# A change to a kernel

A Trainium2 kernel in Tile for eight cores. Each change is traced through the code before it is run; then its result is given, and at the end why.

## The inputs

From the reference program:

~~~python
kernel_name = 'mk_xattn_ffn_d2_seqx_r4_faa24a'
~~~

The reference program's inputs, by name, type and shape, before any split over the cores:

~~~text
x: bfloat16 [4, 512, 512]
ctx_512: bfloat16 [4, 512, 128]
L0_xattn_W_k: bfloat16 [128, 128]
L0_xattn_b_k: bfloat16 [128]
L0_xattn_ln_gamma: bfloat16 [512]
L0_xattn_ln_beta: bfloat16 [512]
L0_ffn_router_w: bfloat16 [16, 512]
L0_ffn_e_bias: bfloat16 [16]
L0_ffn_gate_up_proj: bfloat16 [16, 384, 512]
L0_ffn_down_proj: bfloat16 [16, 512, 192]
L0_ffn_shared_gate_w: bfloat16 [192, 512]
L0_ffn_shared_up_w: bfloat16 [192, 512]
L0_ffn_shared_down_w: bfloat16 [512, 192]
L1_xattn_Wq: bfloat16 [512, 512]
L1_xattn_Wkv_expand: bfloat16 [1024, 128]
L1_xattn_Wout: bfloat16 [512, 512]
L1_ffn_W1: bfloat16 [2048, 512]
L1_ffn_W2: bfloat16 [512, 2048]
~~~

## The kernel

This version passes the check below.

~~~python
import concourse.bass as bass
from concourse import mybir
F32 = mybir.dt.float32
BF = mybir.dt.bfloat16
I16 = mybir.dt.int16
ALU = mybir.AluOpType
ACTF = mybir.ActivationFunctionType
AX = mybir.AxisListType
ENG = mybir.EngineType
P = 128
F, L = 1, 0
def input_shard_spec():
    return {
        "x": (("core_a", "core_b"), None, None),
        "ctx_512": (("core_a", "core_b"), None, None),
    }
def kernel(tc, ins, outs):
    nc = tc.nc
    out = outs[0][:, :, :]
    x_d = ins["x"][:, :, :]
    ctx_d = ins["ctx_512"][:, :, :]
    pid = nc.partition_id()
    par = pid % 2
    from contextlib import ExitStack
    with ExitStack() as st:
        W = st.enter_context(tc.sbuf_pool(name="w", bufs=1))
        WB = st.enter_context(tc.sbuf_pool(name="wb", bufs=1))
        S = st.enter_context(tc.sbuf_pool(name="s", bufs=2))
        R3 = st.enter_context(tc.sbuf_pool(name="r3", bufs=3))
        PS = st.enter_context(tc.psum_pool(name="ps", bufs=5))
        PA = st.enter_context(tc.psum_pool(name="pa", bufs=3))
        st.enter_context(tc.manual_schedule())
        def mm_ps(shape, dt=F32):
            return PS.tile(shape, dt, name="mm", tag="mm")
        def dmaT(dst, src):
            return nc.sync.dma_start_transpose(out=dst, in_=src)
        ctxn = W.tile([P, 4, P], BF, name="ctxn")
        nc.sync.dma_start(out=ctxn[:], in_=ctx_d[0].rearrange("(t p) k -> p t k", p=P))
        Wkn = W.tile([P, P], BF, name="Wkn")
        nc.sync.dma_start(out=Wkn[:], in_=ins["L0_xattn_W_k"][:, :])
        nat = WB.tile([P, 3, 1024], BF, name="nat", tag="guT", bufs=7)
        sgn = nat[0:96, 1, :].rearrange("p (t k) -> p t k", k=512)
        nc.sync.dma_start(out=sgn, in_=ins["L0_ffn_shared_gate_w"][:, :].rearrange("(t p) k -> p t k", p=96))
        sun = nat[0:96, 2, :].rearrange("p (t k) -> p t k", k=512)
        nc.sync.dma_start(out=sun, in_=ins["L0_ffn_shared_up_w"][:, :].rearrange("(t p) k -> p t k", p=96))
        sdn = W.tile([P, 4, 192], BF, name="sdn")
        nc.sync.dma_start(out=sdn[:], in_=ins["L0_ffn_shared_down_w"][:, :].rearrange("(p t) k -> p t k", p=P))
        rn = W.tile([16, 512], BF, name="rn")
        nc.sync.dma_start(out=rn[:], in_=ins["L0_ffn_router_w"][:, :])
        x_bf = W.tile([P, 2, 512], BF, name="x_bf")
        xv = x_d.rearrange("b (s i h) d -> i (b h) s d", s=2, h=2)
        for s in (F, L):
            nc.scalar.dma_start(out=x_bf[:, s, :], in_=xv[:, bass.ds(par, 1), s, :].rearrange("i o d -> i (o d)"))
        Wkvn = nat[:, 0, :].rearrange("p (t k) -> p t k", k=P)
        nc.scalar.dma_start(out=Wkvn, in_=ins["L1_xattn_Wkv_expand"][:, :].rearrange("(p t) k -> p t k", p=P))
        warm = W.tile([P, 1], F32, name="warm")
        nc.vector.memset(warm[:], 0.0)
        warm2 = W.tile([P, 1], F32, name="warm2")
        nc.scalar.activation(out=warm2[:], in_=warm[:], func=ACTF.Exp)
        ident = W.tile([P, P], BF, name="ident")
        nc.gpsimd.memset(ident[:], 1.0)
        nc.gpsimd.affine_select(out=ident[:], in_=ident[:], compare_op=ALU.is_equal, fill=0.0, base=0,
                                pattern=[[-1, P]], channel_multiplier=1)
        g_row = W.tile([P, 512], BF, name="g_row")
        b_row = W.tile([P, 512], BF, name="b_row")
        nc.gpsimd.dma_start(out=g_row[:], in_=ins["L0_xattn_ln_gamma"][:].unsqueeze(0).to_broadcast([P, 512]))
        nc.gpsimd.dma_start(out=b_row[:], in_=ins["L0_xattn_ln_beta"][:].unsqueeze(0).to_broadcast([P, 512]))
        eb_bf = W.tile([P, 16], BF, name="eb_bf")
        nc.gpsimd.dma_start(out=eb_bf[:], in_=ins["L0_ffn_e_bias"][:].unsqueeze(0).to_broadcast([P, 16]))
        gu_d = ins["L0_ffn_gate_up_proj"][:, :, :]
        dn_d = ins["L0_ffn_down_proj"][:, :, :].rearrange("e h i -> (e h) i")
        guT, dT, dR = [], [], []
        for p in range(8):
            g = WB.tile([P, 4, 768], BF, name="guT", tag="guT", bufs=7)
            dmaT(g[:], gu_d[2 * p : 2 * p + 2].rearrange("e r k -> (e r) k"))
            guT.append(g)
            if p % 2 == 0:
                rows = dn_d[1024 * p : 1024 * p + 2048]
                dd = WB.tile([P, 2, 2048], BF, name="dT", tag="dT", bufs=4)
                dmaT(dd[:, 0:1, :], rows[:, 0:128])
                dmaT(dd[:, 1:2, :], rows[:, 64:192])
                for k in range(2):
                    dT.append(dd[:, 0, 1024 * k : 1024 * k + 1024])
                    dR.append(dd[:, 1, 1024 * k : 1024 * k + 1024])
        WqT = W.tile([P, 4, 512], BF, name="WqT")
        dmaT(WqT[:], ins["L1_xattn_Wq"][:, :])
        WoT = W.tile([P, 4, 512], BF, name="WoT")
        dmaT(WoT[:], ins["L1_xattn_Wout"][:, :])
        W1T = W.tile([P, 4, 2048], BF, name="W1T")
        dmaT(W1T[:, :, 0:1024], ins["L1_ffn_W1"][0:1024, :])
        dmaT(W1T[:, :, 1024:2048], ins["L1_ffn_W1"][1024:2048, :])
        W2P = []
        def load_w2(k):
            n = min(6, 16 - 6 * k)
            t = WB.tile([P, 6, 512], BF, name="W2p", tag="guT", bufs=7)
            dmaT(t[:, 0:n, :], ins["L1_ffn_W2"][:, 768 * k : 768 * k + 128 * n])
            W2P.append(t)
        mhalf = W.tile([P, 1], F32, name="mhalf")
        nc.gpsimd.memset(mhalf[:], -0.5)
        one = W.tile([P, 1], BF, name="one")
        nc.gpsimd.memset(one[:], 1.0)
        wm = W.tile([P, 260], F32, name="wm")
        nc.gpsimd.memset(wm[:], 0.0)
        nc.gpsimd.affine_select(out=wm[:], in_=wm[:], compare_op=ALU.is_ge, fill=1e30, base=1,
                                pattern=[[-1, 260]], channel_multiplier=2)
        mask = W.tile([P, 512], F32, name="mask")
        nc.gpsimd.memset(mask[:, 0:256], 0.0)
        V = W.tile([P, 4, 16, 33], BF, name="V")
        nc.vector.memset(V[:], 1.0)
        def rpow(dst, src):
            nc.gpsimd.tensor_tensor(out=dst, in0=src, in1=mhalf[:], op=ALU.pow)
        def ln_stats(src, nm, mul):
            bs = S.tile([P, 6], F32, name="bs", tag=nm + "bs")
            nc.vector.bn_stats(out=bs[:], in_=src)
            mv = S.tile([P, 2], F32, name="mv", tag=nm + "mv")
            nc.vector.bn_aggr(out=mv[:], in_=bs[:])
            ve = S.tile([P, 1], F32, name="ve", tag=nm + "ve")
            c = 1.0 / (mul * mul)
            nc.vector.tensor_scalar(out=ve[:], in0=mv[:, 1:2], scalar1=c, scalar2=1e-5 * c, op0=ALU.mult, op1=ALU.add)
            rs = S.tile([P, 1], F32, name="rs", tag=nm + "rs")
            rpow(rs[:], ve[:])
            return mv, rs
        def ln_T(src, nm, mul=1.0):
            mv, rs = ln_stats(src, nm, mul)
            xn = S.tile([P, 512], BF, name="xn")
            nc.vector.tensor_scalar(out=xn[:], in0=src, scalar1=mv[:, 0:1], scalar2=rs[:], op0=ALU.subtract, op1=ALU.mult)
            return transp(xn[:], nm)
        def transp(src, nm, eng=None):
            tp = mm_ps([P, 4, P], BF)
            for c in range(4):
                nc.tensor.transpose(tp[:, c, :], src[:, c * P : (c + 1) * P], ident[:])
            dst = S.tile([P, 4, P], BF, name="xT", tag="l2xT" if nm == "l2" else "xT")
            (eng or nc.vector.tensor_copy)(out=dst[:], in_=tp[:])
            return dst
        cwT = W.tile([P, 5, P], BF, name="cwT")
        ctxT = cwT[:, 0:4, :].rearrange("p t j -> p (t j)")
        WkT = cwT[:, 4, :]
        kvc = W.tile([P, 4, P], BF, name="kvc")
        kvcT = W.tile([P, 512], BF, name="kvcT")
        eb_row = W.tile([P, 16], F32, name="eb_row")
        rT = W.tile([P, 4, 16], BF, name="rT")
        def g_kv():
            tp = mm_ps([P, 5, P], BF)
            for t in range(4):
                nc.tensor.transpose(tp[:, t, :], ctxn[:, t, :], ident[:])
            nc.tensor.transpose(tp[:, 4, :], Wkn[:], ident[:])
            ms = mm_ps([P, 1])
            for t in range(4):
                nc.tensor.matmul(ms[:], lhsT=ctxn[:, t, :], rhs=one[:], start=(t == 0), stop=(t == 3))
            nc.vector.tensor_copy(out=cwT[:], in_=tp[:])
            mn = W.tile([P, 1], F32, name="mn")
            nc.vector.tensor_scalar(out=mn[:], in0=ms[:], scalar1=-1.0 / 512, scalar2=None, op0=ALU.mult)
            mhi = W.tile([P, 1], BF, name="mhi")
            nc.vector.tensor_copy(out=mhi[:], in_=mn[:])
            mlo = W.tile([P, 1], BF, name="mlo")
            nc.vector.tensor_tensor(out=mlo[:], in0=mn[:], in1=mhi[:], op=ALU.subtract)
            yield
            kvp = mm_ps([P, 4, P])
            for t in range(4):
                nc.tensor.matmul(kvp[:, t, :], lhsT=cwT[:, t, :], rhs=WkT, start=True, stop=False)
                nc.tensor.matmul(kvp[:, t, :], lhsT=mhi[:].to_broadcast([P, P]), rhs=WkT, start=False, stop=False)
                nc.tensor.matmul(kvp[:, t, :], lhsT=mlo[:].to_broadcast([P, P]), rhs=WkT, start=False, stop=True)
            nc.scalar.copy(out=kvc[:], in_=kvp[:])
            kvtp = mm_ps([P, 512])
            nc.tensor.matmul(kvtp[:], lhsT=WkT, rhs=ctxT, start=True, stop=False)
            nc.tensor.matmul(kvtp[:], lhsT=WkT, rhs=mhi[:].to_broadcast([P, 512]), start=False, stop=False)
            nc.tensor.matmul(kvtp[:], lhsT=WkT, rhs=mlo[:].to_broadcast([P, 512]), start=False, stop=True)
            nc.vector.tensor_copy(out=kvcT[:], in_=kvtp[:])
            yield
        x1, x2, x3, xT2, cwbs, acc = [None] * 2, [None] * 2, [None] * 2, [None] * 2, [None] * 2, [None] * 2
        def xt0(s):
            tp = mm_ps([P, 4, P], BF)
            for c in range(4):
                nc.tensor.transpose(tp[:, c, :], x_bf[:, s, c * P : (c + 1) * P], ident[:])
            t = S.tile([P, 4, P], BF, name="xT")
            nc.vector.tensor_copy(out=t[:], in_=tp[:])
            return t
        ve0 = [None, None]
        def x_var(s):
            bs = S.tile([P, 6], F32, name="bs0")
            nc.vector.bn_stats(out=bs[:], in_=x_bf[:, s, :])
            mv = S.tile([P, 2], F32, name="mv0")
            nc.vector.bn_aggr(out=mv[:], in_=bs[:])
            ve0[s] = S.tile([P, 1], F32, name="ve0")
            nc.vector.tensor_scalar(out=ve0[s][:], in0=mv[:, 1:2], scalar1=512e-6, scalar2=512e-11, op0=ALU.mult, op1=ALU.add)
        def g_head(s, xT):
            op_ = mm_ps([P, P])
            for c in range(4):
                nc.tensor.matmul(op_[:], lhsT=kvc[:, c, :], rhs=xT[:, c, :], start=(c == 0), stop=(c == 3))
            oT = S.tile([P, P], BF, name="oT")
            nc.vector.tensor_scalar(out=oT[:], in0=op_[:], scalar1=-1.0, scalar2=None, op0=ALU.mult)
            z = mm_ps([P, 512])
            nc.tensor.matmul(z[:], lhsT=oT[:], rhs=kvcT[:], start=True, stop=True)
            yield
            junk = S.tile([P, 512], BF, name="junk")
            ssq = S.tile([P, 1], F32, name="ssq")
            nc.scalar.activation(out=junk[:], in_=z[:], func=ACTF.Square, accum_out=ssq[:])
            ve2 = S.tile([P, 1], F32, name="ve2")
            nc.vector.scalar_tensor_tensor(out=ve2[:], in0=ssq[:], scalar=1.0 / 512, in1=ve0[s][:], op0=ALU.mult, op1=ALU.add)
            cf = S.tile([P, 1], F32, name="cf")
            rpow(cf[:], ve2[:])
            yield
            u = S.tile([P, 512], F32, name="u")
            nc.vector.scalar_tensor_tensor(out=u[:], in0=z[:], scalar=cf[:], in1=g_row[:], op0=ALU.mult, op1=ALU.mult)
            mx = S.tile([P, 1], F32, name="mx0")
            nc.vector.tensor_tensor_reduce(out=u[:], in0=u[:], in1=b_row[:], scale=1.0, scalar=3e38, op0=ALU.add, op1=ALU.min, accum_out=mx[:])
            es = S.tile([P, 1], F32, name="es0")
            nc.scalar.activation(out=u[:], in_=u[:], func=ACTF.Exp, bias=mx[:], scale=-1.0, accum_out=es[:])
            yield
            ri = S.tile([P, 1], F32, name="ri0")
            nc.vector.reciprocal(out=ri[:], in_=es[:])
            x1[s] = W.tile([P, 512], F32, name="xr", tag=f"xr{s}", bufs=2)
            nc.vector.scalar_tensor_tensor(out=x1[s][:], in0=u[:], scalar=ri[:], in1=x_bf[:, s, :], op0=ALU.mult, op1=ALU.add)
            mv, rs = ln_stats(x1[s][:], "l2", 1.0)
            yield
            xn = S.tile([P, 512], BF, name="xn")
            nc.vector.tensor_scalar(out=xn[:], in0=x1[s][:], scalar1=mv[:, 0:1], scalar2=rs[:], op0=ALU.subtract, op1=ALU.mult)
            xT2[s] = transp(xn[:], "l2", nc.scalar.copy)
            xnf = S.tile([P, 512], F32, name="xnf", tag="u")
            nc.vector.tensor_scalar(out=xnf[:], in0=x1[s][:], scalar1=mv[:, 0:1], scalar2=rs[:], op0=ALU.subtract, op1=ALU.mult)
            xlo = S.tile([P, 512], BF, name="xlo", tag="junk")
            nc.vector.tensor_tensor(out=xlo[:], in0=xnf[:], in1=xn[:], op=ALU.subtract)
            yield
            xloT = transp(xlo[:], "l2lo", nc.scalar.copy)
            lg = mm_ps([P, 16])
            for c in range(8):
                l = xT2[s] if c < 4 else xloT
                nc.tensor.matmul(lg[:], lhsT=l[:, c % 4, :], rhs=rT[:, c % 4, :], start=(c == 0), stop=(c == 7))
            en = S.tile([P, 16], F32, name="en")
            nc.scalar.activation(out=en[:], in_=lg[:], func=ACTF.Exp, scale=-1.0)
            yield
            nc.vector.tensor_scalar(out=en[:], in0=en[:], scalar1=1.0, scalar2=None, op0=ALU.add)
            sc = S.tile([P, 16], F32, name="sc")
            nc.vector.reciprocal(out=sc[:], in_=en[:])
            sel = S.tile([P, 16], F32, name="sel")
            nc.vector.tensor_tensor(out=sel[:], in0=sc[:], in1=eb_row[:], op=ALU.add)
            m8 = S.tile([P, 8], F32, name="m8")
            nc.vector.max(out=m8[:], in_=sel[:])
            nc.vector.tensor_copy(out=m8[:, 4:8], in_=m8[:, 0:4])
            sel2 = S.tile([P, 16], F32, name="sel2")
            nc.vector.match_replace(out=sel2[:], in_to_replace=m8[:], in_values=sel[:], imm_value=-3e38)
            msk = S.tile([P, 16], F32, name="msk")
            nc.vector.tensor_tensor(out=msk[:], in0=sel2[:], in1=sel[:], op=ALU.not_equal)
            ws = S.tile([P, 16], F32, name="ws")
            wsum = S.tile([P, 1], F32, name="wsum")
            nc.vector.tensor_tensor_reduce(out=ws[:], in0=msk[:], in1=sc[:], scale=1.0, scalar=1e-20, op0=ALU.mult, op1=ALU.add, accum_out=wsum[:])
            wr = S.tile([P, 1], F32, name="wr")
            nc.vector.reciprocal(out=wr[:], in_=wsum[:])
            cwb = S.tile([P, 16], BF, name="cwb")
            nc.vector.tensor_scalar(out=cwb[:], in0=ws[:], scalar1=wr[:], scalar2=0.5, op0=ALU.mult, op1=ALU.mult)
            cwbs[s] = cwb
            yield
        sgT = W.tile([P, 4, 192], BF, name="sgT")
        suT = W.tile([P, 4, 192], BF, name="suT")
        sd0 = W.tile([P, 512], BF, name="sd0")
        sd1 = W.tile([P, 512], BF, name="sd1")
        KT = W.tile([P, 4, 512], BF, name="KT")
        WkvT = W.tile([P, 1024], BF, name="WkvT")
        def g_prep():
            for src, dst in ((sgn, sgT), (sun, suT)):
                tp = mm_ps([P, 4, 192], BF)
                for c in range(4):
                    for t in range(2):
                        nc.tensor.transpose(tp[:, c, 96 * t : 96 * t + 96], src[:, t, c * P : (c + 1) * P], ident[0:96, 0:96])
                nc.scalar.copy(out=dst[:], in_=tp[:])
                yield
            for lo, dst in ((0, sd0), (64, sd1)):
                tp = mm_ps([P, 4, P], BF)
                for t in range(4):
                    nc.tensor.transpose(tp[:, t, :], sdn[:, t, lo : lo + 128], ident[:])
                nc.scalar.copy(out=dst[:].rearrange("p (i t) -> p t i", t=4), in_=tp[:])
                yield
            for k in range(2):
                tp = mm_ps([P, 4, P], BF)
                for t in range(4):
                    nc.tensor.transpose(tp[:, t, :], Wkvn[:, 4 * k + t, :], ident[:])
                nc.scalar.copy(out=WkvT[:].rearrange("p (i t) -> p t i", t=8)[:, 4 * k : 4 * k + 4, :], in_=tp[:])
                yield
            for c in range(4):
                kp = mm_ps([P, 512])
                nc.tensor.matmul(kp[:], lhsT=WkvT[:, c * P : (c + 1) * P], rhs=ctxT, start=True, stop=True)
                nc.scalar.copy(out=KT[:, c, :], in_=kp[:])
                yield
            for kt in range(4):
                vp = mm_ps([P, 16, 32])
                nc.tensor.matmul(vp[:].rearrange("p h d -> p (h d)"), lhsT=cwT[:, kt, :], rhs=WkvT[:, 512:1024], start=True, stop=True)
                nc.scalar.copy(out=V[:, kt, :, 0:32], in_=vp[:])
                yield
        rem = [None] * 8
        def load_rem(p):
            rm = WB.tile([P, 4, 2, P], BF, name="rem", tag="rem", bufs=7)
            gv = guT[p][:].rearrange("k c (e g f) -> k c e g f", e=2, g=2)
            for o in range(2):
                nc.gpsimd.tensor_copy(out=rm[:, :, o, :].rearrange("k c (e f) -> k c e f", e=2), in_=gv[:, :, :, o, 128:192])
            rem[p] = rm
            nc.gpsimd.tensor_copy(out=dR[p][0:64, 512:1024], in_=dR[p][64:128, 0:512])
        def gate_up(s, p):
            n = 2 if p == 8 else 3
            gp = mm_ps([P, n, P])
            up = mm_ps([P, n, P])
            gv = guT[p][:].rearrange("k c (e f) -> k c e f", e=2) if p < 8 else None
            for dst, o in ((gp, 0), (up, 192)):
                for m in range(n):
                    for c in range(4):
                        if p == 8:
                            l = (sgT if o == 0 else suT)[:, c, m * 64 : m * 64 + 128]
                        else:
                            l = gv[:, c, m, o : o + 128] if m < 2 else rem[p][:, c, o // 192, :]
                        nc.tensor.matmul(dst[:, m, :], lhsT=l, rhs=xT2[s][:, c, :], start=(c == 0), stop=(c == 3))
            th = R3.tile([P, 3, P], F32, name="th")
            nc.scalar.activation(out=th[:, 0:n, :], in_=gp[:], func=ACTF.Tanh, scale=0.5)
            guw = R3.tile([P, 3, P], BF, name="guw")
            h = R3.tile([P, 3, P], BF, name="h")
            if p == 8:
                us = R3.tile([P, 2, P], BF, name="us", tag="wt")
                nc.scalar.activation(out=us[:], in_=up[:], func=ACTF.Copy, scale=0.5)
                nc.vector.tensor_tensor(out=guw[:, 0:n, :], in0=us[:], in1=gp[:], op=ALU.mult)
                nc.vector.scalar_tensor_tensor(out=h[:, 0:n, :], in0=th[:, 0:n, :], scalar=1.0, in1=guw[:, 0:n, :], op0=ALU.add, op1=ALU.mult)
            else:
                cp = mm_ps([P, 2, P])
                for m in range(2):
                    nc.tensor.matmul(cp[:, m, :], lhsT=cwbs[s][:, 2 * p + m : 2 * p + m + 1].to_broadcast([P, P]), rhs=ident[:], start=True, stop=True)
                cb = R3.tile([P, 3, P], BF, name="cb")
                nc.scalar.copy(out=cb[:, 0:2, :], in_=cp[:])
                nc.scalar.copy(out=cb[0:64, 2, :], in_=cp[0:64, 0, :])
                nc.scalar.copy(out=cb[64:128, 2, :], in_=cp[64:128, 1, :])
                us = R3.tile([P, 3, P], BF, name="us", tag="wt")
                nc.vector.tensor_tensor(out=us[:], in0=cb[:], in1=up[:], op=ALU.mult)
                nc.vector.tensor_tensor(out=guw[:], in0=us[:], in1=gp[:], op=ALU.mult)
                nc.vector.scalar_tensor_tensor(out=h[:], in0=th[:], scalar=1.0, in1=guw[:], op0=ALU.add, op1=ALU.mult)
            return h
        def down(s, p, h, first, last):
            if first:
                acc[s] = PA.tile([P, 512], F32, name="acc", tag="acc")
            n = 2 if p == 8 else 3
            for m in range(n):
                if p == 8:
                    r = (sd0 if m == 0 else sd1)[:]
                else:
                    r = dT[p][:, m * 512 : (m + 1) * 512] if m < 2 else dR[p][:, 512:1024]
                nc.tensor.matmul(acc[s][:], lhsT=h[:, m, :], rhs=r, start=(first and m == 0), stop=(last and m == n - 1))
        def moe_end(s):
            x2[s] = W.tile([P, 512], F32, name="xr", tag=f"xr{s}", bufs=2)
            nc.vector.tensor_tensor(out=x2[s][:], in0=acc[s][:], in1=x1[s][:], op=ALU.add)
        SC = 32.0 ** -0.5
        def g_attn(s):
            nk = 256 * (s + 1)
            nkt = 2 * (s + 1)
            moff = 256 * (1 - s)
            per = 4 // (s + 1)
            mv, rs = ln_stats(x2[s][:], "l3", 1.0)
            yield "ln"
            xn = S.tile([P, 512], BF, name="xn")
            nc.vector.tensor_scalar(out=xn[:], in0=x2[s][:], scalar1=mv[:, 0:1], scalar2=rs[:], op0=ALU.subtract, op1=ALU.mult)
            yield "xn"
            xT3 = transp(xn[:], "l3")
            yield "xT"
            qp = mm_ps([P, 4, P])
            for f in range(4):
                for c in range(4):
                    nc.tensor.matmul(qp[:, f, :], lhsT=WqT[:, c, f * P : (f + 1) * P], rhs=xT3[:, c, :], start=(c == 0), stop=(c == 3))
            qT = S.tile([P, 4, P], BF, name="qT")
            nc.scalar.activation(out=qT[:], in_=qp[:], func=ACTF.Copy, scale=-1.0)
            yield "q"
            o = [PA.tile([P, 8, 33], F32, name="o", tag="acc") for _ in range(2)]
            ao = S.tile([P, 16, 32], BF, name="ao", tag="xn")
            def av(j, pT):
                for hh in range(per):
                    hd = per * j + hh
                    for kt in range(nkt):
                        nc.tensor.matmul(o[hd // 8][:, hd % 8, :], lhsT=pT[:, hh * nkt + kt, :], rhs=V[:, kt, hd, :], start=(kt == 0), stop=(kt == nkt - 1))
                    if hd % 8 == 7:
                        k = hd // 8
                        rr = S.tile([P, 8, 1], F32, name="rr")
                        nc.vector.reciprocal(out=rr[:], in_=o[k][:, :, 32:33])
                        nc.vector.tensor_tensor(out=ao[:, 8 * k : 8 * k + 8, :], in0=o[k][:, :, 0:32], in1=rr[:].to_broadcast([P, 8, 32]), op=ALU.mult)
            pend = []
            for j in range(16 // per):
                pg = R3.tile([P, 1024], BF, name="pg")
                for hh in range(per):
                    hd = per * j + hh
                    sp = mm_ps([P, 512])
                    r = slice(32 * (hd % 4), 32 * (hd % 4) + 32)
                    nc.tensor.matmul(sp[:, 0:nk], lhsT=qT[r, hd // 4, :], rhs=KT[r, hd // 4, 0:nk], start=True, stop=True)
                    sm = R3.tile([P, 512], F32, name="sm")
                    mx = R3.tile([P, 1], F32, name="mx")
                    nc.vector.tensor_tensor_reduce(out=sm[:, 0:nk], in0=sp[:, 0:nk], in1=mask[:, moff : moff + nk], scale=1.0,
                                                   scalar=3e38, op0=ALU.add, op1=ALU.min, accum_out=mx[:])
                    nmx = R3.tile([P, 1], F32, name="nmx")
                    nc.gpsimd.tensor_scalar(out=nmx[:], in0=mx[:], scalar1=SC, scalar2=None, op0=ALU.mult)
                    nc.scalar.activation(out=pg[:, hh * nk : (hh + 1) * nk], in_=sm[:, 0:nk], func=ACTF.Exp, bias=nmx[:], scale=-SC)
                    yield "h"
                pT = R3.tile([P, 8, P], BF, name="pT", bufs=4)
                dmaT(pT[:], pg[:])
                pend.append((j, pT))
                if len(pend) > 2:
                    av(*pend.pop(0))
            for a in pend:
                yield "tail"
                av(*a)
            yield "av"
            aoT = transp(ao[:].rearrange("p h d -> p (h d)"), "ao")
            yield "ao"
            yp = mm_ps([P, 512])
            for c in range(4):
                nc.tensor.matmul(yp[:], lhsT=aoT[:, c, :], rhs=WoT[:, c, :], start=(c == 0), stop=(c == 3))
            x3[s] = W.tile([P, 512], F32, name="xr", tag=f"xr{s}", bufs=2)
            nc.vector.tensor_tensor(out=x3[s][:], in0=yp[:], in1=x2[s][:], op=ALU.add)
            yield "out"
        mines = [None, None]
        def g_ffn(s):
            mv, rs = ln_stats(x3[s][:], "l4", 10.0)
            yield "ln"
            xn = S.tile([P, 512], BF, name="xn")
            nc.vector.tensor_scalar(out=xn[:], in0=x3[s][:], scalar1=mv[:, 0:1], scalar2=rs[:], op0=ALU.subtract, op1=ALU.mult)
            yield "xn"
            xT4 = transp(xn[:], "l4")
            yield "xT"
            fo = PA.tile([P, 512], F32, name="fo", tag="acc")
            pend = []
            def dn(g, a):
                for k in range(4):
                    f = 4 * g + k
                    nc.tensor.matmul(fo[:], lhsT=a[:, k, :], rhs=W2P[f // 6][:, f % 6, :], start=(f == 0), stop=(f == 15))
            for g in range(4):
                fp = mm_ps([P, 4, P])
                for k in range(4):
                    f = 4 * g + k
                    for c in range(4):
                        nc.tensor.matmul(fp[:, k, :], lhsT=W1T[:, c, f * P : (f + 1) * P], rhs=xT4[:, c, :], start=(c == 0), stop=(c == 3))
                q = R3.tile([P, 4, P], I16, name="q", bufs=2)
                nc.vector.tensor_scalar(out=q[:], in0=fp[:], scalar1=32767.0, scalar2=-32768.0, op0=ALU.min, op1=ALU.max)
                a = R3.tile([P, 4, P], BF, name="a")
                nc.scalar.activation(out=a[:], in_=q[:], func=ACTF.Gelu_apprx_tanh, scale=0.1)
                pend.append((g, a))
                if len(pend) > 1:
                    dn(*pend.pop(0))
                yield "g"
            dn(*pend.pop(0))
            mines[s] = W.tile([P, 512], BF, name=f"mine{s}")
            nc.vector.tensor_tensor(out=mines[s][:], in0=fo[:], in1=x3[s][:], op=ALU.add)
            yield "end"
        def send(s):
            every = WB.tile([P, 8, 512], BF, name="every", tag="dT", bufs=4)
            with tc.collective(replica_groups=[list(range(8))], shared_outs=[every[:]], sems=1) as cc:
                (recv,) = cc.sems
                inc = cc.remote_dma_broadcast_einops(every[:], mines[s][:], remote_sem=recv, repeat="R p f -> S p R f")
                cc.wait_inc(recv, inc, acquire=[every[:]])
            ov = out.rearrange("b (s i h) d -> s i b (h d)", s=2, h=2)[s]
            nc.sync.dma_start(out=ov, in_=every[:].rearrange("p (b h) d -> p b (h d)", h=2))
        def step(g, n=1):
            for _ in range(n):
                if next(g, None) is None and g.gi_frame is None:
                    return False
            return True
        kv = g_kv()
        prep = g_prep()
        next(kv)
        xTF = xt0(F)
        x_var(F)
        nc.vector.tensor_scalar(out=b_row[:], in0=b_row[:], scalar1=-1.0, scalar2=None, op0=ALU.mult)
        next(kv)
        xTL = xt0(L)
        hF, hL = g_head(F, xTF), g_head(L, xTL)
        step(hF)
        x_var(L)
        step(hF)
        step(prep)
        step(hL)
        nc.vector.tensor_copy(out=eb_row[:], in_=eb_bf[:])
        rp = mm_ps([P, 4, 16], BF)
        for c in range(4):
            nc.tensor.transpose(rp[:, c, :], rn[:, c * P : (c + 1) * P], ident[0:16, 0:16])
        nc.vector.tensor_copy(out=rT[:], in_=rp[:])
        step(hF)
        step(hL)
        step(prep)
        step(hF)
        step(prep, 2)
        nc.gpsimd.memset(sd1[0:64, :], 0.0)
        step(hL)
        step(hF)
        step(hL)
        step(hF)
        hs = gate_up(F, 8)
        load_rem(0)
        step(hF)
        step(hL)
        step(prep, 2)
        down(F, 8, hs, True, False)
        seq = [(F, 0), (F, 1), (L, 8), (F, 2), (F, 3), (L, 0), (F, 4), (L, 1), (F, 5), (F, 6), (L, 2), (F, 7)]
        prev = None
        def moe_step(s, p):
            nonlocal prev
            h = gate_up(s, p)
            if prev is not None:
                down(*prev)
            prev = (s, p, h, p == 8, p == 7)
        def flush():
            nonlocal prev
            down(*prev)
            prev = None
        nc.vector.tensor_copy(out=mask[:, 256:512], in_=wm[:, bass.ds(1 - par, 256)])
        nr = 1
        for i, (s, p) in enumerate(seq):
            moe_step(s, p)
            step(hL)
            step(prep, 2)
            while nr < min(8, p + 2):
                load_rem(nr)
                nr += 1
        moe_step(L, 3)
        moe_end(F)
        aF, aL = g_attn(F), g_attn(L)
        step(aF, 2)
        load_w2(0)
        moe_step(L, 4)
        step(aF, 2)
        for p in (5, 6, 7):
            moe_step(L, p)
            step(aF, 2)
            load_w2(p - 5) if p > 5 else None
        flush()
        moe_end(L)
        step(aL, 1)
        step(aF, 2)
        step(aL, 1)
        step(aF, 2)
        step(aL, 1)
        step(aF, 2)
        step(aL, 1)
        while step(aF):
            pass
        fF, fL = g_ffn(F), g_ffn(L)
        step(aL, 4)
        step(fF)
        step(aL, 2)
        step(fF)
        step(aL, 2)
        step(fF)
        step(aL, 2)
        while step(aL):
            step(fF)
        while step(fF):
            pass
        send(F)
        while step(fL):
            pass
        send(L)
~~~

## The check

Each version is built for the chip and then run in the instruction-level simulator with its race detector on. The run must end, and the outputs must be finite and agree with the reference within bounds. A version can fail by a data race, a semaphore race, a deadlock, NaN or inf, wrong values, a read of memory that it has not written, or a refusal by the build. The simulator fills memory that was never written with NaN and refuses most reads of bytes that still belong to an earlier tile. Tile gives a tile its slot at its first write; tiles of one tag take their slots in the order in which the code first writes them, while other ready work may be reordered; a deadlock over slots is found when the kernel is built.

## Change 1, to the kernel above

~~~diff
--- before.py
+++ after.py
@@ -8,6 +8,8 @@
 AX = mybir.AxisListType
 ENG = mybir.EngineType
 P = 128
+NG = 8
+NS = 4
 F, L = 1, 0
 def input_shard_spec():
     return {
@@ -34,19 +36,22 @@
             return PS.tile(shape, dt, name="mm", tag="mm")
         def dmaT(dst, src):
             return nc.sync.dma_start_transpose(out=dst, in_=src)
-        ctxn = W.tile([P, 4, P], BF, name="ctxn")
-        nc.sync.dma_start(out=ctxn[:], in_=ctx_d[0].rearrange("(t p) k -> p t k", p=P))
-        Wkn = W.tile([P, P], BF, name="Wkn")
-        nc.sync.dma_start(out=Wkn[:], in_=ins["L0_xattn_W_k"][:, :])
-        nat = WB.tile([P, 3, 1024], BF, name="nat", tag="guT", bufs=7)
+        nat2 = WB.tile([P, 3072], BF, name="nat2", tag="guT", bufs=NG)
+        ctxn = nat2[:, 0:512].rearrange("p (t k) -> p t k", k=P)
+        Wkn = nat2[:, 512:640]
+        sdn = nat2[:, 640:1408].rearrange("p (t k) -> p t k", k=192)
+        rn = nat2[0:16, 1408:1920]
+        g_row = nat2[:, 1920:2432]
+        b_row = nat2[:, 2432:2944]
+        nc.sync.dma_start(out=ctxn, in_=ctx_d[0].rearrange("(t p) k -> p t k", p=P))
+        nc.sync.dma_start(out=Wkn, in_=ins["L0_xattn_W_k"][:, :])
+        nat = WB.tile([P, 3, 1024], BF, name="nat", tag="guT", bufs=NG)
         sgn = nat[0:96, 1, :].rearrange("p (t k) -> p t k", k=512)
         nc.sync.dma_start(out=sgn, in_=ins["L0_ffn_shared_gate_w"][:, :].rearrange("(t p) k -> p t k", p=96))
         sun = nat[0:96, 2, :].rearrange("p (t k) -> p t k", k=512)
         nc.sync.dma_start(out=sun, in_=ins["L0_ffn_shared_up_w"][:, :].rearrange("(t p) k -> p t k", p=96))
-        sdn = W.tile([P, 4, 192], BF, name="sdn")
-        nc.sync.dma_start(out=sdn[:], in_=ins["L0_ffn_shared_down_w"][:, :].rearrange("(p t) k -> p t k", p=P))
-        rn = W.tile([16, 512], BF, name="rn")
-        nc.sync.dma_start(out=rn[:], in_=ins["L0_ffn_router_w"][:, :])
+        nc.sync.dma_start(out=sdn, in_=ins["L0_ffn_shared_down_w"][:, :].rearrange("(p t) k -> p t k", p=P))
+        nc.sync.dma_start(out=rn, in_=ins["L0_ffn_router_w"][:, :])
         x_bf = W.tile([P, 2, 512], BF, name="x_bf")
         xv = x_d.rearrange("b (s i h) d -> i (b h) s d", s=2, h=2)
         for s in (F, L):
@@ -61,17 +66,15 @@
         nc.gpsimd.memset(ident[:], 1.0)
         nc.gpsimd.affine_select(out=ident[:], in_=ident[:], compare_op=ALU.is_equal, fill=0.0, base=0,
                                 pattern=[[-1, P]], channel_multiplier=1)
-        g_row = W.tile([P, 512], BF, name="g_row")
-        b_row = W.tile([P, 512], BF, name="b_row")
-        nc.gpsimd.dma_start(out=g_row[:], in_=ins["L0_xattn_ln_gamma"][:].unsqueeze(0).to_broadcast([P, 512]))
-        nc.gpsimd.dma_start(out=b_row[:], in_=ins["L0_xattn_ln_beta"][:].unsqueeze(0).to_broadcast([P, 512]))
+        nc.gpsimd.dma_start(out=g_row, in_=ins["L0_xattn_ln_gamma"][:].unsqueeze(0).to_broadcast([P, 512]))
+        nc.gpsimd.dma_start(out=b_row, in_=ins["L0_xattn_ln_beta"][:].unsqueeze(0).to_broadcast([P, 512]))
         eb_bf = W.tile([P, 16], BF, name="eb_bf")
         nc.gpsimd.dma_start(out=eb_bf[:], in_=ins["L0_ffn_e_bias"][:].unsqueeze(0).to_broadcast([P, 16]))
         gu_d = ins["L0_ffn_gate_up_proj"][:, :, :]
         dn_d = ins["L0_ffn_down_proj"][:, :, :].rearrange("e h i -> (e h) i")
         guT, dT, dR = [], [], []
         for p in range(8):
-            g = WB.tile([P, 4, 768], BF, name="guT", tag="guT", bufs=7)
+            g = WB.tile([P, 4, 768], BF, name="guT", tag="guT", bufs=NG)
             dmaT(g[:], gu_d[2 * p : 2 * p + 2].rearrange("e r k -> (e r) k"))
             guT.append(g)
             if p % 2 == 0:
@@ -92,7 +95,7 @@
         W2P = []
         def load_w2(k):
             n = min(6, 16 - 6 * k)
-            t = WB.tile([P, 6, 512], BF, name="W2p", tag="guT", bufs=7)
+            t = WB.tile([P, 6, 512], BF, name="W2p", tag="guT", bufs=NG)
             dmaT(t[:, 0:n, :], ins["L1_ffn_W2"][:, 768 * k : 768 * k + 128 * n])
             W2P.append(t)
         mhalf = W.tile([P, 1], F32, name="mhalf")
@@ -143,7 +146,7 @@
             tp = mm_ps([P, 5, P], BF)
             for t in range(4):
                 nc.tensor.transpose(tp[:, t, :], ctxn[:, t, :], ident[:])
-            nc.tensor.transpose(tp[:, 4, :], Wkn[:], ident[:])
+            nc.tensor.transpose(tp[:, 4, :], Wkn, ident[:])
             ms = mm_ps([P, 1])
             for t in range(4):
                 nc.tensor.matmul(ms[:], lhsT=ctxn[:, t, :], rhs=one[:], start=(t == 0), stop=(t == 3))
@@ -161,11 +164,14 @@
                 nc.tensor.matmul(kvp[:, t, :], lhsT=mhi[:].to_broadcast([P, P]), rhs=WkT, start=False, stop=False)
                 nc.tensor.matmul(kvp[:, t, :], lhsT=mlo[:].to_broadcast([P, P]), rhs=WkT, start=False, stop=True)
             nc.scalar.copy(out=kvc[:], in_=kvp[:])
+            mk = mm_ps([P, 1])
+            nc.tensor.matmul(mk[:], lhsT=WkT, rhs=mhi[:], start=True, stop=False)
+            nc.tensor.matmul(mk[:], lhsT=WkT, rhs=mlo[:], start=False, stop=True)
             kvtp = mm_ps([P, 512])
-            nc.tensor.matmul(kvtp[:], lhsT=WkT, rhs=ctxT, start=True, stop=False)
-            nc.tensor.matmul(kvtp[:], lhsT=WkT, rhs=mhi[:].to_broadcast([P, 512]), start=False, stop=False)
-            nc.tensor.matmul(kvtp[:], lhsT=WkT, rhs=mlo[:].to_broadcast([P, 512]), start=False, stop=True)
-            nc.vector.tensor_copy(out=kvcT[:], in_=kvtp[:])
+            nc.tensor.matmul(kvtp[:], lhsT=WkT, rhs=ctxT, start=True, stop=True)
+            mks = W.tile([P, 1], F32, name="mks")
+            nc.vector.tensor_copy(out=mks[:], in_=mk[:])
+            nc.vector.tensor_scalar(out=kvcT[:], in0=kvtp[:], scalar1=mks[:], scalar2=None, op0=ALU.add)
             yield
         x1, x2, x3, xT2, cwbs, acc = [None] * 2, [None] * 2, [None] * 2, [None] * 2, [None] * 2, [None] * 2
         def xt0(s):
@@ -200,10 +206,11 @@
             cf = S.tile([P, 1], F32, name="cf")
             rpow(cf[:], ve2[:])
             yield
-            u = S.tile([P, 512], F32, name="u")
-            nc.vector.scalar_tensor_tensor(out=u[:], in0=z[:], scalar=cf[:], in1=g_row[:], op0=ALU.mult, op1=ALU.mult)
+            u = R3.tile([P, 512], F32, name="u", tag="sm", bufs=NS)
+            nc.vector.scalar_tensor_tensor(out=u[:], in0=z[:], scalar=cf[:], in1=g_row, op0=ALU.mult, op1=ALU.mult)
+            yield
             mx = S.tile([P, 1], F32, name="mx0")
-            nc.vector.tensor_tensor_reduce(out=u[:], in0=u[:], in1=b_row[:], scale=1.0, scalar=3e38, op0=ALU.add, op1=ALU.min, accum_out=mx[:])
+            nc.vector.tensor_tensor_reduce(out=u[:], in0=u[:], in1=b_row, scale=1.0, scalar=3e38, op0=ALU.add, op1=ALU.min, accum_out=mx[:])
             es = S.tile([P, 1], F32, name="es0")
             nc.scalar.activation(out=u[:], in_=u[:], func=ACTF.Exp, bias=mx[:], scale=-1.0, accum_out=es[:])
             yield
@@ -215,8 +222,9 @@
             yield
             xn = S.tile([P, 512], BF, name="xn")
             nc.vector.tensor_scalar(out=xn[:], in0=x1[s][:], scalar1=mv[:, 0:1], scalar2=rs[:], op0=ALU.subtract, op1=ALU.mult)
-            xT2[s] = transp(xn[:], "l2", nc.scalar.copy)
-            xnf = S.tile([P, 512], F32, name="xnf", tag="u")
+            xT2[s] = transp(xn[:], "l2", nc.vector.tensor_copy if s == F else nc.scalar.copy)
+            yield
+            xnf = R3.tile([P, 512], F32, name="xnf", tag="sm", bufs=NS)
             nc.vector.tensor_scalar(out=xnf[:], in0=x1[s][:], scalar1=mv[:, 0:1], scalar2=rs[:], op0=ALU.subtract, op1=ALU.mult)
             xlo = S.tile([P, 512], BF, name="xlo", tag="junk")
             nc.vector.tensor_tensor(out=xlo[:], in0=xnf[:], in1=xn[:], op=ALU.subtract)
@@ -233,7 +241,7 @@
             sc = S.tile([P, 16], F32, name="sc")
             nc.vector.reciprocal(out=sc[:], in_=en[:])
             sel = S.tile([P, 16], F32, name="sel")
-            nc.vector.tensor_tensor(out=sel[:], in0=sc[:], in1=eb_row[:], op=ALU.add)
+            nc.vector.tensor_tensor(out=sel[:], in0=sc[:], in1=eb_row, op=ALU.add)
             m8 = S.tile([P, 8], F32, name="m8")
             nc.vector.max(out=m8[:], in_=sel[:])
             nc.vector.tensor_copy(out=m8[:, 4:8], in_=m8[:, 0:4])
@@ -288,7 +296,7 @@
                 yield
         rem = [None] * 8
         def load_rem(p):
-            rm = WB.tile([P, 4, 2, P], BF, name="rem", tag="rem", bufs=7)
+            rm = WB.tile([P, 4, 2, P], BF, name="rem", tag="rem", bufs=8)
             gv = guT[p][:].rearrange("k c (e g f) -> k c e g f", e=2, g=2)
             for o in range(2):
                 nc.gpsimd.tensor_copy(out=rm[:, :, o, :].rearrange("k c (e f) -> k c e f", e=2), in_=gv[:, :, :, o, 128:192])
@@ -307,16 +315,20 @@
                         else:
                             l = gv[:, c, m, o : o + 128] if m < 2 else rem[p][:, c, o // 192, :]
                         nc.tensor.matmul(dst[:, m, :], lhsT=l, rhs=xT2[s][:, c, :], start=(c == 0), stop=(c == 3))
-            th = R3.tile([P, 3, P], F32, name="th")
+            th = R3.tile([P, 3, P], F32, name="th", tag="sm", bufs=NS)
             nc.scalar.activation(out=th[:, 0:n, :], in_=gp[:], func=ACTF.Tanh, scale=0.5)
-            guw = R3.tile([P, 3, P], BF, name="guw")
+            return gp, up, th
+        def glue(s, p, gp, up, th):
+            n = 2 if p == 8 else 3
             h = R3.tile([P, 3, P], BF, name="h")
+            w = R3.tile([P, 3, P], BF, name="wt")
             if p == 8:
-                us = R3.tile([P, 2, P], BF, name="us", tag="wt")
-                nc.scalar.activation(out=us[:], in_=up[:], func=ACTF.Copy, scale=0.5)
-                nc.vector.tensor_tensor(out=guw[:, 0:n, :], in0=us[:], in1=gp[:], op=ALU.mult)
-                nc.vector.scalar_tensor_tensor(out=h[:, 0:n, :], in0=th[:, 0:n, :], scalar=1.0, in1=guw[:, 0:n, :], op0=ALU.add, op1=ALU.mult)
+                nc.gpsimd.tensor_scalar(out=w[:, 0:n, :], in0=th[:, 0:n, :], scalar1=0.5, scalar2=0.5, op0=ALU.mult, op1=ALU.add)
+                t = R3.tile([P, 3, P], BF, name="t")
+                nc.vector.tensor_tensor(out=t[:, 0:n, :], in0=w[:, 0:n, :], in1=gp[:], op=ALU.mult)
+                nc.vector.tensor_tensor(out=h[:, 0:n, :], in0=t[:, 0:n, :], in1=up[:], op=ALU.mult)
             else:
+                nc.gpsimd.tensor_scalar(out=w[:], in0=th[:], scalar1=1.0, scalar2=None, op0=ALU.add)
                 cp = mm_ps([P, 2, P])
                 for m in range(2):
                     nc.tensor.matmul(cp[:, m, :], lhsT=cwbs[s][:, 2 * p + m : 2 * p + m + 1].to_broadcast([P, P]), rhs=ident[:], start=True, stop=True)
@@ -324,10 +336,11 @@
                 nc.scalar.copy(out=cb[:, 0:2, :], in_=cp[:])
                 nc.scalar.copy(out=cb[0:64, 2, :], in_=cp[0:64, 0, :])
                 nc.scalar.copy(out=cb[64:128, 2, :], in_=cp[64:128, 1, :])
-                us = R3.tile([P, 3, P], BF, name="us", tag="wt")
-                nc.vector.tensor_tensor(out=us[:], in0=cb[:], in1=up[:], op=ALU.mult)
-                nc.vector.tensor_tensor(out=guw[:], in0=us[:], in1=gp[:], op=ALU.mult)
-                nc.vector.scalar_tensor_tensor(out=h[:], in0=th[:], scalar=1.0, in1=guw[:], op0=ALU.add, op1=ALU.mult)
+                t = R3.tile([P, 3, P], BF, name="t")
+                nc.vector.tensor_tensor(out=t[:], in0=cb[:], in1=gp[:], op=ALU.mult)
+                guw = R3.tile([P, 3, P], BF, name="guw")
+                nc.vector.tensor_tensor(out=guw[:], in0=t[:], in1=up[:], op=ALU.mult)
+                nc.vector.tensor_tensor(out=h[:], in0=guw[:], in1=w[:], op=ALU.mult)
             return h
         def down(s, p, h, first, last):
             if first:
@@ -382,7 +395,7 @@
                     sp = mm_ps([P, 512])
                     r = slice(32 * (hd % 4), 32 * (hd % 4) + 32)
                     nc.tensor.matmul(sp[:, 0:nk], lhsT=qT[r, hd // 4, :], rhs=KT[r, hd // 4, 0:nk], start=True, stop=True)
-                    sm = R3.tile([P, 512], F32, name="sm")
+                    sm = R3.tile([P, 512], F32, name="sm", bufs=NS)
                     mx = R3.tile([P, 1], F32, name="mx")
                     nc.vector.tensor_tensor_reduce(out=sm[:, 0:nk], in0=sp[:, 0:nk], in1=mask[:, moff : moff + nk], scale=1.0,
                                                    scalar=3e38, op0=ALU.add, op1=ALU.min, accum_out=mx[:])
@@ -458,41 +471,51 @@
         next(kv)
         xTF = xt0(F)
         x_var(F)
-        nc.vector.tensor_scalar(out=b_row[:], in0=b_row[:], scalar1=-1.0, scalar2=None, op0=ALU.mult)
+        nc.vector.tensor_scalar(out=b_row, in0=b_row, scalar1=-1.0, scalar2=None, op0=ALU.mult)
         next(kv)
+        hF = g_head(F, xTF)
+        step(hF)
+        step(prep, 2)
         xTL = xt0(L)
-        hF, hL = g_head(F, xTF), g_head(L, xTL)
-        step(hF)
         x_var(L)
-        step(hF)
-        step(prep)
-        step(hL)
-        nc.vector.tensor_copy(out=eb_row[:], in_=eb_bf[:])
+        hL = g_head(L, xTL)
+        step(hF)
+        step(hL)
+        step(prep, 2)
+        nc.vector.tensor_copy(out=eb_row, in_=eb_bf[:])
         rp = mm_ps([P, 4, 16], BF)
         for c in range(4):
             nc.tensor.transpose(rp[:, c, :], rn[:, c * P : (c + 1) * P], ident[0:16, 0:16])
+        step(hF)
+        step(hL)
+        step(hF)
         nc.vector.tensor_copy(out=rT[:], in_=rp[:])
-        step(hF)
-        step(hL)
-        step(prep)
-        step(hF)
+        step(hL)
         step(prep, 2)
+        step(hF)
+        step(prep, 2)
+        step(hL)
+        step(prep, 1)
         nc.gpsimd.memset(sd1[0:64, :], 0.0)
-        step(hL)
-        step(hF)
-        step(hL)
-        step(hF)
-        hs = gate_up(F, 8)
+        step(hF)
+        step(hF)
+        fs = gate_up(F, 8)
         load_rem(0)
         step(hF)
         step(hL)
-        step(prep, 2)
+        f0 = gate_up(F, 0)
+        step(hF)
+        hs = glue(F, 8, *fs)
+        step(hL)
         down(F, 8, hs, True, False)
-        seq = [(F, 0), (F, 1), (L, 8), (F, 2), (F, 3), (L, 0), (F, 4), (L, 1), (F, 5), (F, 6), (L, 2), (F, 7)]
+        step(hL)
+        load_rem(1)
         prev = None
-        def moe_step(s, p):
+        nr = 2
+        def moe_step(s, p, gu=None, mid=None):
             nonlocal prev
-            h = gate_up(s, p)
+            gu = gu or gate_up(s, p)
+            h = glue(s, p, *gu)
             if prev is not None:
                 down(*prev)
             prev = (s, p, h, p == 8, p == 7)
@@ -500,47 +523,62 @@
             nonlocal prev
             down(*prev)
             prev = None
+        moe_step(F, 0, f0)
+        step(hL)
+        step(prep, 1)
+        moe_step(F, 1)
+        step(hL)
         nc.vector.tensor_copy(out=mask[:, 256:512], in_=wm[:, bass.ds(1 - par, 256)])
-        nr = 1
+        seq = [(L, 8), (F, 2), (L, 0), (F, 3), (F, 4), (L, 1), (F, 5), (L, 2), (F, 6), (L, 3), (F, 7)]
         for i, (s, p) in enumerate(seq):
+            if s == F:
+                while nr < min(8, p + 2):
+                    load_rem(nr)
+                    nr += 1
             moe_step(s, p)
-            step(hL)
-            step(prep, 2)
-            while nr < min(8, p + 2):
-                load_rem(nr)
-                nr += 1
-        moe_step(L, 3)
+            step(prep, 1)
+        aF, aL = g_attn(F), g_attn(L)
+        moe_step(L, 4)
         moe_end(F)
-        aF, aL = g_attn(F), g_attn(L)
+        step(aF, 2)
+        moe_step(L, 5)
         step(aF, 2)
         load_w2(0)
-        moe_step(L, 4)
+        moe_step(L, 6)
+        step(aF, 3)
+        moe_step(L, 7)
         step(aF, 2)
-        for p in (5, 6, 7):
-            moe_step(L, p)
-            step(aF, 2)
-            load_w2(p - 5) if p > 5 else None
         flush()
+        load_w2(1)
+        load_w2(2)
         moe_end(L)
+        step(aL)
+        step(aF, 2)
+        step(aL)
+        step(aF, 2)
+        step(aL)
+        step(aF, 1)
+        step(aL)
+        for _ in range(6):
+            step(aF)
+        fF, fL = g_ffn(F), g_ffn(L)
+        step(aL, 2)
+        step(aF)
+        step(aL, 2)
+        step(aF)
         step(aL, 1)
-        step(aF, 2)
-        step(aL, 1)
-        step(aF, 2)
-        step(aL, 1)
-        step(aF, 2)
-        step(aL, 1)
+        step(aF)
+        step(aL, 2)
         while step(aF):
-            pass
-        fF, fL = g_ffn(F), g_ffn(L)
-        step(aL, 4)
+            step(aL)
         step(fF)
         step(aL, 2)
         step(fF)
         step(aL, 2)
         step(fF)
-        step(aL, 2)
         while step(aL):
             step(fF)
+        step(fL)
         while step(fF):
             pass
         send(F)
~~~

### Trace

1. The hunks in order.
 - Constants `NG = 8` and `NS = 4`.
 - `ctxn`, `Wkn`, `sdn`, `rn`, `g_row` and `b_row` become slices of a new tile `nat2` under tag `guT`, whose bufs go from 7 to 8. Their DMAs and readers change from `x[:]` to `x`.
 - `g_kv`: a new PSUM tile `mk`. The mean term of `kvcT` moves from two broadcast matmuls to a per-partition scalar `mks`.
 - `g_head`: `u` and `xnf` move to tag `sm` with 4 bufs, two yields are added, the F copy of `xT2` goes to VectorE, and `eb_row[:]` becomes `eb_row`.
 - `load_rem`: `rem` has 8 bufs.
 - `gate_up` now stops after `th` (tag `sm`). A new `glue` does the elementwise part, with `w` on GpSimd.
 - The driver is reordered: prologue, `seq`, attention, `load_w2` and FFN steps.

2. The `nat2` layout has columns 0-512, 512-640, 640-1408 (4*192 = 768), 1408-1920, 1920-2432 and 2432-2944, all within 3072. No two views overlap. `rn` takes partitions 0:16 and its transpose uses `ident[0:16, 0:16]`, which agrees. Each view has its own DMA under the same name before its first reader. The in-place negation of `b_row` still comes before the first `in1=b_row`.

3. Does tag `guT` jam? First writes go nat2, nat, g0..g5 (8 slots), then g6, g7, then three `W2p`. g6's DMA on the sync queue waits for `nat` or `nat2`. The readers of `nat2` are `ctxn` and `Wkn` (kv), `sdn` (prep 3 and 4), `rn` (`rp`), `g_row` (up to L3) and `b_row` (up to L4). None of these needs data queued on sync behind g6: they use kv, x and the small weights. g7 waits for the other of the two; `nat` is last read by the `Wkvn` transposes in prep 6. g6 is first read by `load_rem(6)`, far later. `W2p` 0, 1 and 2 reuse g0, g1 and g2, whose last readers are (L,0), (L,1) and (L,2), all ahead of `load_w2(0)`. No cycle.

4. Space per partition: the extra `guT` slot is +6144, the removed tiles are 1024+256+1536+1024+1024+1024 = -5888, `u` is -4096, `th` is -4608, `sm` is +2048, `rem` is +2048, and `t` is 3*768 = +2304. `mks` is small. The net is about -2 KiB, so the change shrinks the footprint. PSUM stays at 5+3 banks.

5. In `g_kv`, `mk[i] = sum_k WkT[k,i]*(mhi+mlo)[k]`, which is what each column of the broadcast matmuls added. `kvcT = kvtp + mks` is the same sum, with a [P,1] fp32 SBUF scalar and one PSUM tensor input. The Trainium skill's PSUM page allows at most one PSUM tensor input to a VectorE instruction; this has one. `mk` and `kvtp` are separate tiles, so their start flags do not share a bank.

6. Generator steps. `g_head` now runs: 1 z, 2 cf, 3 u, 4 exp, 5 x1 and stats, 6 xT2, 7 xlo, 8 en, 9 cwb. The driver gives F1, prep 2, F2, L1, prep 4, F3, L2, F4, rT copy, L3, prep 6, F5, prep 8, L4, prep 9, F6, F7, `gate_up(F, 8)`, F8, L5, `gate_up(F, 0)`, F9, `glue(F,8)`, L6, `down`, L7, `glue(F,0)`, L8, prep 10, (F,1), L9, then `seq`.
 - `gate_up(F,8)` needs `xT2[F]` (F6) and `sgT`/`suT` (prep 1 and 2): present.
 - `rT` is copied before L8 and F8.
 - `glue(F,0)` needs `cwbs[F]` (F9): present.
 - (L,8) needs `xT2[L]` (L6), and (L,0) needs `cwbs[L]` (L9): present.
 - `sd1` is written by prep 4 and its lower half cleared before `down(F,8)`.
 - Prep has 14 yields; 10 plus 11 trips of `seq` finish it before attention reads `KT` and `V`.

7. `load_rem`: 0 and 1 are explicit, then `nr = 2`. (F,2) loads 2 and 3, (F,3) loads 4, (F,6) loads 7, and (F,7) finds all loaded. Each L pair follows its F pair, so `rem[p]` and the copied half of `dR[p]` exist. Eight bufs hold all eight.

8. Does tag `sm` jam? First writes: uF (F3), uL (L3), xnfF (F7), th(F,8), th(F,0), xnfL (L7), th(F,1), th(L,8). The fifth takes the place of uF, done at F5. The sixth takes xnfF, done at F7. The seventh takes uL, done at L5. The eighth takes th(F,8), read by `glue(F,8)`. Each release is earlier in the code. Later, each `th` is read in its own `glue`, and each attention `sm` by the following Exp.

9. PSUM tag `mm`, 5 slots. The peak is gp8, up8, gpF0, upF0, four live, with F8's `tp` and `lg` released by a scalar copy and the scalar Exp before that. F9 takes none, `glue(F,8)` takes none and frees two, and L6 then has room. Early, `zF`, `zL` and `rp` can be live together, leaving two for prep. If slots rotated strictly, `upF0` would wait for VectorE to finish with gp8, but that work needs only th8, `w`, up8 and F9, none of which needs `upF0`. Closed.

10. `glue` arithmetic. For p=8, `(0.5*th+0.5)*gp*up` equals the old `(th+1)*(0.5*up)*gp`. Otherwise `cb*gp*up*(th+1)` is the same product in another order, with bf16 roundings of similar size. `w` is GpSimd reading SBUF `th`, so GpSimd does not touch PSUM. Each VectorE multiply has one PSUM input. For n=2 only `0:n` is read and written.

11. Accumulation. (F,8) opens acc F, (L,8) opens acc L, and `prev` carries the rest. `moe_step(L,4)` issues `down(F,7)` with stop, then `moe_end(F)`. `flush()` closes (L,7) before `moe_end(L)`. Starts and stops are matched.

12. Attention. aF does 4 steps, then 3+2 heads, 2+2+1+6 to head 16, then three steps (tail, tail, av), then ao and out inside the `while`. `x3[F]` exists before the first `step(fF)`. aL has 9 heads by then, so its first `av` is later: tag `acc` holds oL0, oL1 and fo in its three slots after oF0 and oF1 are read. `pT` has at most three live with four slots. Tag `xn` order is aF xn, aL xn, aoF, aoL, fF xn, fL xn, with at most two live. `step(fL)` follows the end of aL, so `x3[L]` is there. `load_w2(1)` and `load_w2(2)` precede the FFN's use of `W2P`.

13. `eb_row` remains `W.tile([P, 16], F32, name="eb_row")`, yet `out=eb_row` and `in1=eb_row` now pass the tile itself, where every other whole-tile operand is indexed. Does the builder accept a bare tile as an operand? The printed lines do not settle it, and the Trainium skill does not say. If accepted, it means the whole [P,16], written before F9 reads it. If not, the build stops in Python. This remains open.

14. Weighing: no data, slot or value fault follows from the printed lines. The riskiest new memory use is `nat2` sharing `guT`; it closes because its last reader, `in1=b_row` in L4, precedes any need for g6. The residual risk is the bare `eb_row`, which would be a build refusal. The forecast is a pass, with that one doubt.

Verdict before the run: it passes the check (chance of passing: 71 in 100).

### Result

The version passed the check.

## Why change 1 passed

A near version was refused by the build:

~~~text
ValueError: Not enough space for pool "r3" with 40.9375 kb per partition, max_allocated=0 in MemoryType.SB. There was 31.09375 kb per partition left
Pool allocated at kernel.py:37
~~~

From that version to this one (the hunks that bear on the fault; 4 others are left out):

~~~diff
--- before.py
+++ after.py
@@ -10,4 +10,5 @@
 P = 128
 NG = 8
+NS = 4
 F, L = 1, 0
 def input_shard_spec():
@@ -36,8 +37,13 @@
         def dmaT(dst, src):
             return nc.sync.dma_start_transpose(out=dst, in_=src)
-        ctxn = W.tile([P, 4, P], BF, name="ctxn")
-        nc.sync.dma_start(out=ctxn[:], in_=ctx_d[0].rearrange("(t p) k -> p t k", p=P))
-        Wkn = W.tile([P, P], BF, name="Wkn")
-        nc.sync.dma_start(out=Wkn[:], in_=ins["L0_xattn_W_k"][:, :])
+        nat2 = WB.tile([P, 3072], BF, name="nat2", tag="guT", bufs=NG)
+        ctxn = nat2[:, 0:512].rearrange("p (t k) -> p t k", k=P)
+        Wkn = nat2[:, 512:640]
+        sdn = nat2[:, 640:1408].rearrange("p (t k) -> p t k", k=192)
+        rn = nat2[0:16, 1408:1920]
+        g_row = nat2[:, 1920:2432]
+        b_row = nat2[:, 2432:2944]
+        nc.sync.dma_start(out=ctxn, in_=ctx_d[0].rearrange("(t p) k -> p t k", p=P))
+        nc.sync.dma_start(out=Wkn, in_=ins["L0_xattn_W_k"][:, :])
         nat = WB.tile([P, 3, 1024], BF, name="nat", tag="guT", bufs=NG)
         sgn = nat[0:96, 1, :].rearrange("p (t k) -> p t k", k=512)
@@ -45,8 +51,6 @@
         sun = nat[0:96, 2, :].rearrange("p (t k) -> p t k", k=512)
         nc.sync.dma_start(out=sun, in_=ins["L0_ffn_shared_up_w"][:, :].rearrange("(t p) k -> p t k", p=96))
-        sdn = W.tile([P, 4, 192], BF, name="sdn")
-        nc.sync.dma_start(out=sdn[:], in_=ins["L0_ffn_shared_down_w"][:, :].rearrange("(p t) k -> p t k", p=P))
-        rn = W.tile([16, 512], BF, name="rn")
-        nc.sync.dma_start(out=rn[:], in_=ins["L0_ffn_router_w"][:, :])
+        nc.sync.dma_start(out=sdn, in_=ins["L0_ffn_shared_down_w"][:, :].rearrange("(p t) k -> p t k", p=P))
+        nc.sync.dma_start(out=rn, in_=ins["L0_ffn_router_w"][:, :])
         x_bf = W.tile([P, 2, 512], BF, name="x_bf")
         xv = x_d.rearrange("b (s i h) d -> i (b h) s d", s=2, h=2)
@@ -63,8 +67,6 @@
         nc.gpsimd.affine_select(out=ident[:], in_=ident[:], compare_op=ALU.is_equal, fill=0.0, base=0,
                                 pattern=[[-1, P]], channel_multiplier=1)
-        g_row = W.tile([P, 512], BF, name="g_row")
-        b_row = W.tile([P, 512], BF, name="b_row")
-        nc.gpsimd.dma_start(out=g_row[:], in_=ins["L0_xattn_ln_gamma"][:].unsqueeze(0).to_broadcast([P, 512]))
-        nc.gpsimd.dma_start(out=b_row[:], in_=ins["L0_xattn_ln_beta"][:].unsqueeze(0).to_broadcast([P, 512]))
+        nc.gpsimd.dma_start(out=g_row, in_=ins["L0_xattn_ln_gamma"][:].unsqueeze(0).to_broadcast([P, 512]))
+        nc.gpsimd.dma_start(out=b_row, in_=ins["L0_xattn_ln_beta"][:].unsqueeze(0).to_broadcast([P, 512]))
         eb_bf = W.tile([P, 16], BF, name="eb_bf")
         nc.gpsimd.dma_start(out=eb_bf[:], in_=ins["L0_ffn_e_bias"][:].unsqueeze(0).to_broadcast([P, 16]))
@@ -205,9 +207,9 @@
             rpow(cf[:], ve2[:])
             yield
-            u = S.tile([P, 512], F32, name="u")
-            nc.vector.scalar_tensor_tensor(out=u[:], in0=z[:], scalar=cf[:], in1=g_row[:], op0=ALU.mult, op1=ALU.mult)
+            u = R3.tile([P, 512], F32, name="u", tag="sm", bufs=NS)
+            nc.vector.scalar_tensor_tensor(out=u[:], in0=z[:], scalar=cf[:], in1=g_row, op0=ALU.mult, op1=ALU.mult)
             yield
             mx = S.tile([P, 1], F32, name="mx0")
-            nc.vector.tensor_tensor_reduce(out=u[:], in0=u[:], in1=b_row[:], scale=1.0, scalar=3e38, op0=ALU.add, op1=ALU.min, accum_out=mx[:])
+            nc.vector.tensor_tensor_reduce(out=u[:], in0=u[:], in1=b_row, scale=1.0, scalar=3e38, op0=ALU.add, op1=ALU.min, accum_out=mx[:])
             es = S.tile([P, 1], F32, name="es0")
             nc.scalar.activation(out=u[:], in_=u[:], func=ACTF.Exp, bias=mx[:], scale=-1.0, accum_out=es[:])
@@ -223,5 +225,5 @@
             xT2[s] = transp(xn[:], "l2", nc.vector.tensor_copy if s == F else nc.scalar.copy)
             yield
-            xnf = S.tile([P, 512], F32, name="xnf", tag="u")
+            xnf = R3.tile([P, 512], F32, name="xnf", tag="sm", bufs=NS)
             nc.vector.tensor_scalar(out=xnf[:], in0=x1[s][:], scalar1=mv[:, 0:1], scalar2=rs[:], op0=ALU.subtract, op1=ALU.mult)
             xlo = S.tile([P, 512], BF, name="xlo", tag="junk")
@@ -314,5 +316,5 @@
                             l = gv[:, c, m, o : o + 128] if m < 2 else rem[p][:, c, o // 192, :]
                         nc.tensor.matmul(dst[:, m, :], lhsT=l, rhs=xT2[s][:, c, :], start=(c == 0), stop=(c == 3))
-            th = R3.tile([P, 3, P], F32, name="th")
+            th = R3.tile([P, 3, P], F32, name="th", tag="sm", bufs=NS)
             nc.scalar.activation(out=th[:, 0:n, :], in_=gp[:], func=ACTF.Tanh, scale=0.5)
             return gp, up, th
@@ -394,5 +396,5 @@
                     r = slice(32 * (hd % 4), 32 * (hd % 4) + 32)
                     nc.tensor.matmul(sp[:, 0:nk], lhsT=qT[r, hd // 4, :], rhs=KT[r, hd // 4, 0:nk], start=True, stop=True)
-                    sm = R3.tile([P, 512], F32, name="sm")
+                    sm = R3.tile([P, 512], F32, name="sm", bufs=NS)
                     mx = R3.tile([P, 1], F32, name="mx")
                     nc.vector.tensor_tensor_reduce(out=sm[:, 0:nk], in0=sp[:, 0:nk], in1=mask[:, moff : moff + nk], scale=1.0,
~~~

The change could most easily have broken on SBUF space. The near version's message says `r3` needed 40.9375 KiB with 31.09375 KiB left, short by 9.84375 KiB, or 10080 bytes.

The lines that differ recover more than that:
- Ahead of `r3`, six `W` tiles become views of `nat2`, which frees 1024+256+1536+1024+1024+1024 = 5888 bytes. `rn` counts 1024 although it uses 16 partitions.
- `tag="guT", bufs=NG` already held eight slots in the near version, so `nat2` adds none.
- Moving `u` and `xnf` out of `S` frees 2*2048 = 4096 bytes.
- Inside `r3`, dropping `th`'s own 3*1536 bytes and raising `sm` from three to four slots saves 4608-2048 = 2560 bytes.

The total is 12544 bytes. `r3` falls to 38.4375 KiB against 40.84375 KiB left, a margin of 2464 bytes by this count. The deciding rule, that a pool must fit in what remains, comes from the message.

Sharing stays safe because both first holders of `guT`, `nat2` and `nat`, finish without data from `g6` or `g7`, and each `sm` tile is last read before code that needs its slot again. The pass agrees with this and settles nothing about the chip.

The trace in hindsight. Steps 3, 4 and 8 decided it. Step 4's net of about -2 KiB recounts as -2048 bytes plus `mks`, and so needs no knowledge of the earlier headroom.

Step 12 is false in "Tag `xn` order is aF xn, aL xn, aoF, aoL, fF xn, fL xn". `aoL` is first written when `av` reaches head 7, in group 1, which runs only after head 16 of aL. fF's `xn` is written after 11 heads, so the order is aoF, fF xn, aoL, fL xn. The limit of two live tiles still holds.

Step 10 is false in "Each VectorE multiply has one PSUM input": the last multiply for p < 8, `in0=guw[:], in1=w[:]`, reads two SBUF tiles and none from PSUM. No multiply has more than one PSUM input, so the limit still holds.

Step 13 left the bare `eb_row` open as unknown builder behaviour; the pass shows that the builder accepts it.

To carry over. When small tiles are folded into a shared slot and temporaries into a shared tag, count the bytes each pool gains or loses, then check that every sharer's last reader needs no data from what waits for its slot, nor from anything queued behind that.
